# A change to a kernel

A Trainium2 kernel in raw Bass. Each change is traced through the code before it is run; then its result is given, and at the end why.

## The inputs

The reference program's inputs, by name, type and shape:

~~~text
x: float32 [16, 128, 512]
ctx_2048: float32 [16, 128, 512]
L0_xattn_w: float32 [512]
L0_xattn_u: float32 [512]
L0_ffn_gate_w: float32 [8, 512]
L0_ffn_expert_gate_w: float32 [8, 256, 512]
L0_ffn_expert_up_w: float32 [8, 256, 512]
L0_ffn_expert_down_w: float32 [8, 512, 256]
L0_ffn_shared_gate_w: float32 [1024, 512]
L0_ffn_shared_up_w: float32 [1024, 512]
L0_ffn_shared_down_w: float32 [512, 1024]
L0_ffn_shared_expert_gate_w: float32 [1, 512]
~~~

## The kernel

This version passes the check below. Parts that the changes do not touch are left out, as marked.

~~~python
from contextlib import ExitStack
import concourse.bass as bass
from concourse import mybir
F32, F16, I32, U32 = mybir.dt.float32, mybir.dt.float16, mybir.dt.int32, mybir.dt.uint32
ALU, ACT, AX = mybir.AluOpType, mybir.ActivationFunctionType, mybir.AxisListType
ds = bass.ds
P = 128
B, T, H = 16, 128, 512
E, IE, IS, TOPK = 8, 256, 1024, 2
HC = H // P
IC = IE // P
SU = IS // IE
NSLOT = (TOPK * B * T + E * (P - 1)) // P
# ... lines 14 to 19 stand in the diff
XS = 1024.0
EPS = 1e-5
RN = E + 1
SHARED, ROUTER = E, E + 1
S_GU, S_D, TANH, KAPPA, YINV = range(5)
HI_LO = [(0, 0), (0, 1), (1, 0)]
WKV0 = E * UW
SH0 = WKV0 + 4 * 2 * H
N_EXP = SU * B
GATHERS = NB
RESULTS = 4
# ... lines 31 to 34 left out
TOP_STEPS, GATE_STEPS, NORM_STEPS, SCALE_STEPS = 3, 1, 3, 10
CONSTS_FIRST, CONSTS, WKVC = 9, 19, 6
LIST_STEPS, ZEROS, PROBS = 5, 8, 4
PART = B - 3
WAIT_STEPS = 5
def wait_from(eng, sem, value):
    if not (isinstance(value, int) and value <= 0):
        eng.wait_ge(sem, value)
def span(ap, start, n):
    return ap[:, start:start + n] if isinstance(start, int) else ap[:, ds(start, n)]
def rows(dram, t):
    return dram[t * P:(t + 1) * P, :] if isinstance(t, int) else dram[ds(t * P, P), :]
SQUARED_IN = [2] + list(range(3, 2 * E - 2, 2))
def squares_of(i):
    return SQUARED_IN.index(i) if i in SQUARED_IN else None
def turns(turn, first=0):
    for i in range(first, B):
        turn(i, None if i < LAG else i - LAG, squares_of(i), squares_of(i - 1), squares_of(i - 2),
             0 if i == SQUARED_IN[0] + 2 else squares_of(i - 3) or None)
class Link:
    def __init__(self, eng, sem):
        self.eng, self.sem, self.n = eng, sem, 0
    def __call__(self, ins):
        self.n += 1
        ins.then_inc(self.sem, 1)
        self.eng.wait_ge(self.sem, self.n)
def build(nc, x, ctx_t, wu, wr, wgu, wd, out):
    ctx = ExitStack()
    with ctx:
        def sb(name, shape, dt=F32):
            return ctx.enter_context(nc.sbuf_tensor(name, shape, dt))
        def bank(name):
            return ctx.enter_context(nc.psum_tensor(name, [P, 512], F32))
        def sems(names):
            return [ctx.enter_context(nc.semaphore(n)) for n in names.split()]
        xn_dram = nc.dram_tensor("xn_rows", (B * T + P, XW), F32).ap()
        ids_dram = nc.dram_tensor("lists", ((LISTS + 1) * P, LW), I32).ap()
        ids_tiles = ids_dram.rearrange("(r p) a -> r (p a)", p=P)
        wall = sb("wall", [P, SH0 + SU * UW])
        wall16 = wall[:, :].bitcast(F16)
        xt = sb("xt", [P, NX * 2 * H], F16)
        xb, cb = sb("xb", [P, NB * XW]), sb("cb", [P, 2 * H])
        kb, yb, xnb = sb("kb", [P, H]), sb("yb", [P, H]), sb("xnb", [P, H])
# ... lines 78 to 85 stand in the diff
        wkvc, wu_sb = sb("wkvc", [P, 8, HC]), sb("wu_sb", [P, 2 * HC])
        wr_raw, wr_hl = sb("wr_raw", [P, HC * RN]), sb("wr_hl", [P, 2, HC * RN], F16)
        st6, mv, nrm = sb("st6", [P, 2, 6]), sb("mv", [P, 2, 2]), sb("nrm", [P, 2, 4])
        mhalf, warm = sb("mhalf", [P, 1]), sb("warm", [P, 1])
        ssq, ssqe = sb("ssq", [P, 2 * SU]), sb("ssqe", [P, 4])
        scw, scf, sci = sb("scw", [P, 2]), sb("scf", [P, 10]), sb("sci", [P, 9], I32)
        scl = sb("scl", [P, (E + 2) * 5])
        lga, mxa, ix8 = sb("lga", [P, B * RN]), sb("mxa", [P, B * 8]), sb("ix8", [P, 8], U32)
        sg = sb("sg", [P, 1])
        chosen = sb("chosen", [P, TOPK])
        gate = sb("gate", [P, B])
        ones2, mask, pos2 = sb("ones2", [P, TOPK, E]), sb("mask", [P, E], F16), sb("pos2", [P, TOPK, E])
# ... lines 98 to 114 stand in the diff
        ye = [wall[:, SH0 + r * H:SH0 + (r + 1) * H] for r in range(RESULTS)]
        zeros, pad_rows = xb[:, 3 * XW:3 * XW + H], xb[:, 4 * XW:4 * XW + P * LW]
# ... lines 117 to 123 stand in the diff
        xn_st, out_st = sems("xn_st out_st")
        added, waits_rdy = sems("added0 added1 added2 added3"), sems("waits_rdy")[0]
        consts, tables, tables_act = sems("consts tables tables_act")
        stat1, agg1, norm1, k_rdy, k_t, kp1, exps, v1, v2 = sems(
            "stat1 agg1 norm1 k_rdy k_t kp1 exps v1 v2")
        scans, nd, rcp, ymul, y_rdy, y_t, x1_rdy, stat2, agg2, norm2 = sems(
# ... lines 130 to 136 stand in the diff
            "masked ranked listed scattered probs_st weighed rt rt_exp rt_tiles rt_pos pads_rdy may_add")
        ids_zero, ids_zst, ids_ld, ids_f, ids_t, ids_rdy = sems("ids_zero ids_zst ids_ld ids_f ids_t ids_rdy")
        gather = sems("gather0 gather1 gather2 gather3 gather4 gather5")
        g_t, g_hi, g_lo, wr_lo, last_lo, half_rdy, waited = sems("g_t g_hi g_lo wr_lo last_lo half_rdy waited")
        def wkv(t, r, n=1):
            if isinstance(t, int):
                return wall[:, WKV0 + ((t % 2) * 4 + r) * H:WKV0 + ((t % 2) * 4 + r + n) * H]
            return wall[:, ds((t % 2) * (4 * H) + (WKV0 + r * H), n * H)]
# ... lines 145 to 158 left out
        def gate_up(base, lo, c, n=1):
            return split(base, lo * GUW + c * 2 * IE, n * 2 * IE)
        def down(base, lo, c, n=1):
            return split(base, 2 * GUW + lo * DW + c * H, n * H)
        def scale(row, k):
            return span(scl, row * 5 + k, 1)
# ... lines 165 to 171 left out
        def _(sp):
            def load_x(t):
                wait_from(sp, out_st, (t - (NB - 1)) * 16)
                wait_from(sp, x_ld, t * 16)
                if t == 3:
                    sp.wait_ge(ids_zst, ZEROS * 16)
                sp.dma_start(xrow(t), rows(x, t)).then_inc(x_ld, 16)
            def load_ctx(t):
                wait_from(sp, y_rdy, t - 1)
                wait_from(sp, c_ld, t * 16)
                sp.dma_start(part(cb, t), rows(ctx_t, t)).then_inc(c_ld, 16)
            def store_xn(t):
                sp.wait_ge(xn_rdy, t + 1)
                sp.dma_start(rows(xn_dram, t)[:, 0:H], xnb[:]).then_inc(xn_st, 16)
            def store_sum(j):
                sp.wait_ge(dn_free, j + 1)
                wait_from(sp, out_st, j * 16)
                sp.dma_start(rows(out, j), xrow(j)).then_inc(out_st, 16)
            def store_probs(k, first, last):
# ... lines 191 to 206 stand in the diff
            load_ctx(0)
            for s in range(SU):
                sp.dma_start(span(wall, (4 + s) * UW, GUW), wgu[E + s]).then_inc(sh_ld[s], 16)
                sp.dma_start(span(wall, (4 + s) * UW + GUW, DW), wd[E + s]).then_inc(sh_ld[s], 16)
                if s == 0:
                    load_x(1)
                    load_ctx(1)
            load_x(2)
            sp.wait_ge(ids_zero, 2)
            sp.dma_start(xn_dram[PADS:PADS + P, 0:H], zeros).then_inc(ids_zst, 16)
            sp.dma_start(xn_dram[PADS:PADS + P, H:XW], zeros[:, 0:E]).then_inc(ids_zst, 16)
            for r in range(RESULTS):
                sp.dma_start(out[PADS + r * P:PADS + (r + 1) * P, :], zeros).then_inc(ids_zst, 16)
# ... lines 220 to 251 stand in the diff
                    else:
                        earlier = sp.value_load(before_i[0:1, r * NSLOT + j:r * NSLOT + j + 1],
                                                min_val=16, max_val=16 * ((NSLOT + RESULTS - 1) // RESULTS))
                        sp.wait_ge(added[r], earlier)
                        plain(sp, earlier)
                sp.sem_inc(may_add, 1)
            sp.wait_ge(out_st, 16 * B)
            for r in range(RESULTS):
                sp.wait_ge(added[r], 16 * ((NSLOT + RESULTS - 1 - r) // RESULTS))
        @block.gpsimd
        def _(pool):
            link = Link(pool, consts)
            link(pool.memset(ones[:], 1.0))
            link(pool.memset(ident[:], 0.0))
            link(pool.affine_select(out=ident[:], in_=ident[:], compare_op=ALU.not_equal, fill=1.0,
                                    base=0, pattern=[[-1, P]], channel_multiplier=1))
            link(pool.iota(decay[:], [[0, HC], [1, T]], base=0, channel_multiplier=0,
                           allow_small_or_imprecise_dtypes=True))
            for buf in (ssqe, ssq, scf, sci):
                link(pool.memset(buf[:], 0))
            link(pool.memset(mhalf[:], -0.5))
            assert link.n == CONSTS_FIRST
            def other_consts():
                link(pool.memset(all16[:], 1.0))
                link(pool.affine_select(out=tri16[:], in_=all16[:], compare_op=ALU.is_gt, fill=0.0,
                                        base=0, pattern=[[1, P]], channel_multiplier=-1))
                link(pool.iota(toki[:], [[P, B], [0, LW]], base=0, channel_multiplier=1))
                for buf, pattern, channel in ((iota8, [[1, E]], 0), (iotaj, [[1, NSLOT]], 0), (iotap, [[0, 1]], 1),
                                              (starts, [[B * T, E]], 0), (counts, [[B * T, E]], 0),
# ... lines 281 to 287 stand in the diff
                pool.iota(pad_rows.bitcast(I32), [[1, P], [0, LW]], base=PADS, channel_multiplier=0).then_inc(ids_zero, 1)
            def norm(t, k, stats_rdy, steps, used):
                pool.wait_ge(stats_rdy, t + 1)
                wait_from(pool, used, t)
                nc.gpsimd.tensor_scalar(nrm[:, k, 0:1], mv[:, k, 1:2], EPS, None, ALU.add).then_inc(steps, 1)
# ... lines 293 to 311 left out
            def expert_lo(e, k):
# ... lines 313 to 318 left out
                ins = nc.gpsimd.tensor_tensor(lo, span(wall, raw, GUW // 2), hi, ALU.subtract)
                if k == 2:
                    ins.then_inc(w_lo, 1)
            def scales(k, row):
                base = 0 if isinstance(k, int) and k == 0 else k * SCALE_STEPS + 1
                TS, n = nc.gpsimd.tensor_scalar, 0
                def step(ins, wait=True):
                    nonlocal n
                    n += 1
                    ins.then_inc(scale_step, 1)
                    if wait:
                        pool.wait_ge(scale_step, base + n)
# ... lines 331 to 352 left out
            def shared_d_lo(s):
                raw, base = (4 + s) * UW, sh_base(s)
                pool.wait_ge(sh_d_ws, s + 1)
                nc.gpsimd.tensor_tensor(down(base, 1, 0, IC), span(wall, raw + GUW, DW), down(base, 0, 0, IC),
                                        ALU.subtract).then_inc(sh_d_lo, 1)
# ... lines 358 to 374 left out
            def turn(i, j, sq_e, hi_e, ws_e, lo_e):
# ... lines 376 to 413 left out
            pool.indirect_dma_start(ids_back, None, ids_tiles,
                                    bass.IndirectOffsetOnAxis(ap=listi[0:NSLOT, 0:1], axis=0)).then_inc(ids_ld, 16)
# ... lines 416 to 428 left out
            def add_rows(j):
                pool.wait_ge(dn_free, j + (B + 1))
# ... lines 431 to 433 left out
                pool.indirect_dma_start(out, bass.IndirectOffsetOnAxis(ap=idsa[:, j:j + 1], axis=0), ye[j % RESULTS],
                                        None, compute_op=ALU.add).then_inc(added[j % RESULTS], 16)
# ... lines 436 to 443 left out
        def _(act):
            def square(src, junk, n, out1):
                nc.scalar.activation(junk, src, ACT.Square, accum_out=out1).then_inc(sq, 1)
# ... lines 447 to 452 left out
            def first_norm(t):
                act.wait_ge(norm1, (t + 1) * NORM_STEPS)
                wait_from(act, k_t, t)
                nc.scalar.activation(kb[:], xrow(t), ACT.Identity, bias=nrm[:, 0, 3:4],
                                     scale=nrm[:, 0, 2:3]).then_inc(k_rdy, 1)
            def second_norm(t):
# ... lines 459 to 461 left out
                nc.scalar.activation(xnb[:], xrow(t), ACT.Identity, bias=nrm[:, 1, 3:4],
                                     scale=nrm[:, 1, 2:3]).then_inc(xn_rdy, 1)
# ... lines 464 to 469 left out
            def act_hi(t):
                act.wait_ge(xn_t, t + 1)
                if not isinstance(t, int) or t >= NX:
                    act.wait_ge(gu, (t - NX + 1) * SU)
                nc.scalar.activation(xt_row(t, 0), XT[:], ACT.Copy, scale=XS).then_inc(x_hi, 1)
            def router_out(t):
                act.wait_ge(logits, t + 1)
                nc.scalar.activation(lga[:, t * RN:(t + 1) * RN], LG[:, 0:RN], ACT.Copy, scale=scale(ROUTER, YINV)).then_inc(lg_rdy, 1)
                act.wait_ge(lg_rdy, t + 1)
                wait_from(act, gated, t * GATE_STEPS)
                nc.scalar.activation(sg[:], lga[:, t * RN + E:(t + 1) * RN], ACT.Tanh, scale=0.5).then_inc(gate_tanh, 1)
            def probs_exp(k, first, last):
                act.wait_ge(rt, k * PROBS + 1)
                nc.scalar.activation(r_d[:, first * E:last * E], r_d[:, first * E:last * E], ACT.Exp).then_inc(rt_exp, 1)
            def unit_tanh(n, par, row):
                act.wait_ge(gu, n + 1)
                wait_from(act, h_rdy, n - 1)
# ... lines 487 to 495 stand in the diff
                square(span(wall, (4 + s) * UW, GUW), span(wall, sh_base(s), GUW), GUW, ssq[:, s:s + 1])
            def d_square(s):
                square(span(wall, (4 + s) * UW + GUW, DW), span(wall, sh_base(s) + GUW, DW), DW, ssq[:, SU + s:SU + s + 1])
            def shared_gu_hi(s):
                act.wait_ge(scale_step, 2 * SCALE_STEPS + 1)
                nc.scalar.activation(gate_up(sh_base(s), 0, 0, HC), span(wall, (4 + s) * UW, GUW), ACT.Copy,
                                     scale=scale(SHARED, S_GU)).then_inc(sh_gu_hi, 1)
            def shared_d_split(s):
                raw = span(wall, (4 + s) * UW + GUW, DW)
                nc.scalar.activation(down(sh_base(s), 0, 0, IC), raw, ACT.Copy,
                                     scale=scale(SHARED, S_D)).then_inc(sh_d_hi, 1)
                act.wait_ge(sh_d_hi, s + 1)
# ... lines 508 to 514 stand in the diff
                square(span(wall, (e + 1) * UW + k * n, n), junk[:], n, ssqe[:, (0, 2, 1)[k]:(0, 2, 1)[k] + 1])
            def expert_piece(e, k):
                half = GUW // 2
                raw = span(wall, (e + 1) * UW + k % 3 * half, half)
# ... lines 519 to 521 left out
                if k < 3:
                    hi = split(e * UW, k * half, half) if k < 2 else down(e * UW, 0, 0, IC)
                    nc.scalar.activation(hi, raw, ACT.Copy, scale=scale(e, S_GU if k < 2 else S_D)).then_inc(w_hi, 1)
                else:
                    act.wait_ge(w_hi, e * 3 + (2 + k - 3))
                    nc.scalar.activation(raw, raw, ACT.Copy, scale=scale(e, S_GU if k < 5 else S_D)).then_inc(w_ws, 1)
# ... lines 528 to 536 left out
            nc.scalar.activation(wr_hl[:, 0, :], wr_raw[:], ACT.Copy, scale=scale(ROUTER, S_GU)).then_inc(w_hi, 1)
# ... lines 538 to 551 left out
            def turn(i, j, sq_e, hi_e, ws_e, lo_e):
# ... lines 553 to 591 left out
            def gathered_hi(j, r):
                act.wait_ge(g_t, j + 1)
                wait_from(act, gu, N_EXP + j - 1)
                nc.scalar.activation(xe[r][:, 0:H], XT[:], ACT.Copy, scale=XS).then_inc(g_hi, 1)
            n = SU * (B - LAG)
            unit_hi(n - 1, 1)
            second_norm(B - 1)
            unit_tanh(n, 0, SHARED)
            router_out(B - 2)
            act_hi(B - 1)
            unit_hi(n, 0)
            router_out(B - 1)
            unit_tanh(n + 1, 1, SHARED)
            expert_square(E - 1, 0)
            unit_hi(n + 1, 1)
            unit_tanh(n + 2, 0, SHARED)
            expert_square(E - 1, 1)
            expert_square(E - 1, 2)
            unit_hi(n + 2, 0)
            unit_tanh(n + 3, 1, SHARED)
            probs_exp(1, PART, B)
            n = SU * (B - 1)
            unit_hi(n - 1, 1)
            unit_tanh(n, 0, SHARED)
            unit_hi(n, 0)
            unit_tanh(n + 1, 1, SHARED)
            expert_piece(E - 1, 0)
            unit_hi(n + 1, 1)
            unit_tanh(n + 2, 0, SHARED)
            expert_piece(E - 1, 1)
            expert_piece(E - 1, 2)
            unit_hi(n + 2, 0)
            gathered_hi(0, 0)
# ... lines 625 to 633 stand in the diff
                expert_unit(j, j % 2, ahead=j < NSLOT - 1)
            unit_hi(N_EXP + NSLOT - 1, 0)
        @block.tensor
        def _(pe):
            def transposes(dst, src, n, done):
                for c in range(n):
                    ins = nc.tensor.transpose(dst[:, c * P:(c + 1) * P], src[:, c * P:(c + 1) * P], ident[:])
                ins.then_inc(done, 1)
# ... lines 642 to 653 left out
            def router(t, sums_before=None):
# ... lines 655 to 660 left out
                for m in range(3 * HC):
                    c, (xp, wp) = m // 3, HI_LO[m % 3]
                    ins = nc.tensor.matmul(LG[:, 0:RN], span(xt, (t % NX) * (2 * H) + (xp * H + c * P), P),
                                           wr_hl[:, wp, c * RN:(c + 1) * RN], start=m == 0, stop=m == 3 * HC - 1)
                ins.then_inc(logits, 1)
            def sum_squares(k, squares, routed):
# ... lines 667 to 669 left out
                if isinstance(k, int) and k == 1:
                    nc.tensor.matmul(LG[:, 0:2 * SU], ones[:], ssq[:], start=True, stop=True).then_inc(sq_sum, 1)
# ... lines 672 to 674 left out
            def ranks(t, routed=None):
                pe.wait_ge(masked, t * 2 + 2)
                pe.wait_ge(lg_rdy, t + 2 if routed is None else routed)
                nc.tensor.matmul(LG[:, 16:16 + E], tri16[:], mask[:], start=True, stop=True)
                nc.tensor.matmul(LG[:, 16 + E:16 + 2 * E], all16[:], mask[:], start=True, stop=True).then_inc(ranked, 1)
            def products(par, lhs, base, first, last):
                for m in range(first, last):
                    c, (xp, wp) = m // 3, HI_LO[m % 3]
# ... lines 683 to 699 stand in the diff
                wait_from(pe, h_rdy, n - 1)
                products(par, lhs, base, 0, 3)
                if between is not None:
# ... lines 703 to 711 stand in the diff
            def shared_down(j, u):
                return sh_base(u), u == 0, u == SU - 1, j
            def shared_units(j, beside=lambda u: None, between={}, beyond={}):
                lhs = lambda xp, c: span(xt, (j % NX) * (2 * H) + (xp * H + c * P), P)
                pe.wait_ge(x_lo, j + 1)
# ... lines 717 to 728 stand in the diff
            keys_t(0)
            sum_squares(0, 1, 0)
            keys_t(1)
            y_back(0)
            xn_t_(0)
            sum_squares(1, 2 * SU + 1, 0)
# ... lines 735 to 737 left out
            def turn(i, j, sq_e, hi_e, ws_e, lo_e):
# ... lines 739 to 754 left out
            def gathered_t(j, r):
                pe.wait_ge(gather[r], 16 * (j // GATHERS + 1) if isinstance(j, int)
# ... lines 757 to 779 left out
            def lists_t():
                pe.wait_ge(ids_f, 1)
                nc.tensor.transpose(KT[:, 0:NSLOT], ids_float, ident[0:NSLOT, 0:NSLOT]).then_inc(ids_t, 1)
            shared_units(B - LAG, last_of_mix, between={0: third_last_ranks},
                         beyond={1: last_router, 2: last_ranks})
            shared_units(B - LAG + 1, beyond={1: lists_t, 3: lambda: gathered_t(0, 0)})
            def expert_of(j):
                return pe.value_load(span(eidi[0:1, :], j, 1), min_val=0, max_val=E - 1) * UW
            base_of = []
            def next_slot(j):
                base_of.append(expert_of(j))
                if j > 0:
                    gathered_t(j, j % GATHERS)
            def expert_unit(j, ahead=True):
# ... lines 794 to 800 stand in the diff
            pe.wait_ge(w_lo, E - 1)
            pe.wait_ge(rt_pos, 3)
# ... lines 803 to 812 stand in the diff
            def grid(ap):
                return ap.rearrange("p (c t) -> p c t", t=T)
            def keys(t):
                dve.wait_ge(k_t, t + 1)
                wait_from(dve, ymul, t - 1)
                TT(wkv(t, 1), KT[:], growth[:], ALU.subtract).then_inc(kp1, 1)
            def scan_e(t):
                dve.wait_ge(c_ld, t * 16 + 16)
                dve.wait_ge(v1, t + 1)
                nc.vector.tensor_tensor_scan(wkv(t, 0), decay[:], wkv(t, 0), 0.0, ALU.mult, ALU.add).then_inc(scans, 1)
            def scan_ev(t):
                nc.vector.tensor_tensor_scan(wkv(t, 1), decay[:], wkv(t, 1), 0.0, ALU.mult, ALU.add).then_inc(scans, 1)
            def add_now(t):
                dve.wait_ge(scans, t * 2 + 2)
                dve.wait_ge(v2, t + 1)
                now, before = grid(wkv(t, 2, 2))[:, :, 1:T], grid(wkv(t, 0, 2))[:, :, 0:T - 1]
                TT(now, now, before, ALU.add).then_inc(nd, 1)
# ... lines 830 to 846 left out
            def residual_and_stats(t):
                dve.wait_ge(y_t, t + 1)
                TT(xrow(t), YT[:], xrow(t), ALU.add).then_inc(x1_rdy, 1)
# ... lines 850 to 852 left out
            def act_lo(t):
                dve.wait_ge(x_hi, t + 1)
                STT(xt_row(t, 1), XT[:], XS, xt_row(t, 0), ALU.mult, ALU.subtract).then_inc(x_lo, 1)
            def small_steps(t=None, l=None, k=None):
                TS, base = nc.vector.tensor_scalar, None if l is None else l * LIST_STEPS
# ... lines 858 to 860 left out
                if k is not None:
# ... lines 862 to 864 left out
                    if isinstance(k, int) and k == 1:
                        ins = nc.vector.tensor_reduce(scw[:], LG[:, 0:2 * SU].rearrange("p (a s) -> p a s", s=SU),
                                                      AX.X, ALU.max)
                    else:
                        ins = nc.vector.tensor_copy(scw[:], LG[:, 0:2])
                    ins.then_inc(sq_red, 1)
                if l is not None:
                    dve.wait_ge(ranked, l + 1)
                    TT(pos[:], counts[:], LG[:, 16:16 + E], ALU.add).then_inc(listed, 1)
# ... lines 874 to 876 left out
                if k is not None:
                    dve.wait_ge(sq_red, k + 1)
                    TS(sci[:, 0:2], scw[:].bitcast(I32), 23, None, ALU.logical_shift_right).then_inc(exponents, 1)
                if l is not None:
                    dve.wait_ge(listed, base + 1)
                    TT(counts[:], counts[:], LG[:, 16 + E:16 + 2 * E], ALU.add).then_inc(listed, 1)
                    TT(pos2[:], ones2[:], pos[:].unsqueeze(1).to_broadcast([P, TOPK, E]), ALU.mult).then_inc(listed, 1)
                if t is not None:
                    dve.wait_ge(gate_tanh, t + 1)
                    TS(span(gate, t, 1), sg[:], 1.0, half_y[:], ALU.add, ALU.mult).then_inc(gated, 1)
                if k is not None:
                    dve.wait_ge(exponents, k * 3 + 1)
                    TS(sci[:, 2:4], sci[:, 0:2], 1, None, ALU.add).then_inc(exponents, 1)
                if l is not None:
                    dve.wait_ge(listed, base + 3)
                    nc.vector.tensor_reduce(posf[:], pos2[:], AX.X, ALU.add).then_inc(listed, 1)
# ... lines 893 to 899 left out
                if l is not None:
                    dve.wait_ge(listed, base + 4)
                    TS(posi[:, l * TOPK:(l + 1) * TOPK], posf[:], 1.0, None, ALU.mult).then_inc(listed, 1)
            def choices(t):
                dve.wait_ge(top, t * TOP_STEPS + TOP_STEPS)
                wait_from(dve, listed, t * LIST_STEPS)
                TT(ones2[:], iota8[:].unsqueeze(1).to_broadcast([P, TOPK, E]),
                   chosen[:].unsqueeze(2).to_broadcast([P, TOPK, E]), ALU.is_equal).then_inc(masked, 1)
                dve.wait_ge(masked, t * 2 + 1)
                TT(mask[:], ones2[:, 0, :], ones2[:, 1, :], ALU.add).then_inc(masked, 1)
            def shared_gu_lo(s):
                base = sh_base(s)
                dve.wait_ge(sh_gu_hi, s + 1)
                STT(gate_up(base, 1, 0, HC), span(wall, (4 + s) * UW, GUW), scale(SHARED, S_GU),
                    gate_up(base, 0, 0, HC), ALU.mult, ALU.subtract).then_inc(sh_gu_lo, 1)
            def last_expert_lo(k):
                e = E - 1
                if k == 0:
                    dve.wait_ge(w_hi, 3 * E)
                    STT(gate_up(e * UW, 1, 0, HC), span(wall, (e + 1) * UW, GUW), scale(e, S_GU),
                        gate_up(e * UW, 0, 0, HC), ALU.mult, ALU.subtract)
                else:
                    dve.wait_ge(w_hi, 1 + 3 * E)
                    STT(down(e * UW, 1, 0, IC), span(wall, (e + 1) * UW + GUW, DW), scale(e, S_D),
                        down(e * UW, 0, 0, IC), ALU.mult, ALU.subtract).then_inc(last_lo, 1)
            def hidden(n, par, row):
# ... lines 926 to 937 stand in the diff
                STT(xrow(j), DN[:], span(gate, j, 1), xrow(j), ALU.mult, ALU.add).then_inc(dn_free, 1)
            first_stats(0)
            dve.wait_ge(consts, CONSTS_FIRST)
            dve.wait_ge(small_ld, 32)
            link = Link(dve, tables)
            w, u = wu_sb[:, 0:HC], wu_sb[:, HC:2 * HC]
            k_ = [wkvc[:, r, :] for r in range(8)]
            link(nc.vector.tensor_scalar(k_[0], w, 0.0, None, ALU.max))
            link(nc.vector.tensor_scalar(k_[1], k_[0], -1.0, None, ALU.mult))
# ... lines 947 to 973 left out
            STT(wr_hl[:, 1, :], wr_raw[:], scale(ROUTER, S_GU), wr_hl[:, 0, :], ALU.mult,
                ALU.subtract).then_inc(wr_lo, 1)
# ... lines 976 to 982 left out
            def turn(i, j, sq_e, hi_e, ws_e, lo_e):
                n = j * SU
                later = j is not None and j > 0
# ... lines 986 to 989 left out
                if later:
                    hidden_lo(n - 1, 1)
                add_now(i)
                if i >= 3:
                    choices(i - 3)
                hidden(n, 0, SHARED)
# ... lines 996 to 1006 stand in the diff
                hidden(n + 1, 1, SHARED)
                if i == LAG:
                    shared_gu_lo(3)
                if i + 1 < B:
                    keys(i + 1)
                reciprocals(i, 1, 2)
# ... lines 1013 to 1018 stand in the diff
                    nc.vector.tensor_scalar(half_y[:], scale(SHARED, YINV), 0.5, None, ALU.mult).then_inc(half_rdy, 1)
                    dve.wait_ge(half_rdy, 1)
                small_steps(None if i < 2 else i - 2, None if i < 3 else i - 3, None if sq_e is None else sq_e + 2)
                if i == B - 1:
                    choices(B - 3)
                hidden_lo(n + 2, 0)
                hidden(n + 3, 1, SHARED)
            step = Link(dve, rt)
            def logits_off_max(first, last):
                if first == 0:
                    dve.wait_ge(y_rdy, B - 1)
                dve.wait_ge(top, TOP_STEPS * last)
# ... lines 1031 to 1043 left out
            def rows_of_lists():
# ... lines 1045 to 1059 left out
                TS(listi[:], r_of[:, 1:2], iotap[:], float(LISTS), ALU.add, ALU.min).then_inc(rt_pos, 1)
            def experts_of_slots():
# ... lines 1062 to 1065 left out
                nc.vector.tensor_scalar(eidi[:], r_eid, float(E - 1), None, ALU.min).then_inc(rt_pos, 2)
                cmp = r_cmp.rearrange("p (j e) -> p j e", e=E)
                TT(pad_of[:], cmp[:, :, E - 1], own_pads[:, 0:NSLOT], ALU.mult).then_inc(pads_rdy, 1)
            def earlier_adds():
                TS, wait_step = nc.vector.tensor_scalar, Link(dve, waits_rdy)
                cmp = r_cmp.rearrange("p (j e) -> p j e", e=E)
                dve.wait_ge(pads_rdy, 1)
                dve.wait_ge(rt_pos, 3)
                wait_step(TT(cmp, cmp, r_end.unsqueeze(1).to_broadcast([P, NSLOT, E]), ALU.mult))
# ... lines 1075 to 1081 stand in the diff
            turns(turn, LAG)
            def gathered_lo(j, r):
                dve.wait_ge(g_hi, j + 1)
                STT(xe[r][:, H:2 * H], XT[:], XS, xe[r][:, 0:H], ALU.mult, ALU.subtract).then_inc(g_lo, 1)
            n = SU * (B - LAG)
            residual_and_stats(B - 1)
            small_steps(l=B - 3)
            hidden_lo(n - 1, 1)
            hidden(n, 0, SHARED)
            small_steps(t=B - 2)
# ... lines 1092 to 1104 stand in the diff
            logits_off_max(PART, B)
            probabilities(1, PART, B)
            n = SU * (B - 1)
            small_steps(k=E + 1)
            hidden_lo(n - 1, 1)
# ... lines 1110 to 1112 left out
            nc.vector.tensor_copy(ids_float.unsqueeze(2), ids_back.rearrange("r (p a) -> r p a", a=LW)[:, :, 0:1]
                                  ).then_inc(ids_f, 1)
            hidden_lo(n, 0)
            dve.wait_ge(ids_t, 1)
            nc.vector.tensor_copy(idsi[:], KT[:, 0:NSLOT]).then_inc(ids_rdy, 1)
# ... lines 1118 to 1126 stand in the diff
            hidden(n + 3, 1, SHARED)
            expert_at = []
            def expert_rows(j):
                if j >= RESULTS:
                    dve.wait_ge(added[j % RESULTS], 16 * (j // RESULTS))
                dve.wait_ge(weighed, j + 1)
                dve.wait_ge(dn, j + (N_EXP + 1))
                nc.vector.tensor_scalar(ye[j % RESULTS], DN[:], scale(expert_at[j], YINV), span(wsl, j, 1), ALU.mult,
                                        ALU.mult).then_inc(dn_free, 1)
# ... lines 1136 to 1159 stand in the diff
    from concourse.bass_utils import run_bass_kernel_spmd
    def halves(gate, up):
        both = np.stack([gate.reshape(-1, IE, HC, P), up.reshape(-1, IE, HC, P)], axis=1)
        return both.transpose(0, 4, 3, 1, 2).reshape(-1, P, GUW)
    def downs(w):
        return w.reshape(-1, H, IC, P).transpose(0, 3, 2, 1).reshape(-1, P, DW)
# ... lines 1166 to 1185 left out
~~~

## The check

Each version is built for the chip and then run in the instruction-level simulator with its race detector on. The run must end, and the outputs must be finite and agree with the reference within bounds. A version can fail by a data race, a semaphore race, a deadlock, NaN or inf, wrong values, a read of memory that it has not written, or a refusal by the build. The simulator fills memory that was never written with NaN and refuses most reads of bytes that still belong to an earlier tile.

## Change 1, to the kernel above

~~~diff
--- before.py
+++ after.py
@@ -14,6 +14,8 @@
 GUW, DW = HC * 2 * IE, IC * H
 UW = GUW + DW
 LAG = 2
+HX = 3
+PIECES = 6
 NX = LAG + 1
 NB = 6
 SPLIT0 = 1
@@ -78,8 +80,9 @@
         by_time = sb("by_time", [P, 2 * HC * T])
         growth, decay = by_time[:, 0:HC * T], by_time[:, HC * T:2 * HC * T]
         th = [sb(f"th{i}", [P, IE]) for i in range(2)]
-        hb = [sb(f"hb{i}", [P, IE]) for i in range(2)]
-        hx = [sb(f"hx{i}", [P, 2 * IE], F16) for i in range(2)]
+        hb1 = sb("hb1", [P, IE])
+        hr = [sb(f"hr{i}", [P, 2 * IE], F16) for i in range(2)]
+        hx = [sb(f"hx{i}", [P, 2 * IE], F16) for i in range(HX)]
         junk = sb("junk", [P, GUW // 2], mybir.dt.bfloat16)
         ident, ones = sb("ident", [P, P]), sb("ones", [P, P])
         all16, tri16 = sb("all16", [P, P], F16), sb("tri16", [P, P], F16)
@@ -98,17 +101,17 @@
         starts, counts, pos = sb("starts", [P, E]), sb("counts", [P, E]), sb("pos", [P, E])
         posf = sb("posf", [P, TOPK])
         posi, toki, listi = sb("posi", [P, B * TOPK], I32), sb("toki", [P, B * LW], I32), sb("listi", [P, 1], I32)
-        eidi, idsi, wsl = sb("eidi", [P, NSLOT], I32), sb("idsi", [P, NSLOT], I32), sb("wsl", [P, NSLOT])
         iota8, iotaj, iotap = sb("iota8", [P, E]), sb("iotaj", [P, NSLOT]), sb("iotap", [P, 1])
         half_y = sb("half_y", [P, 1])
-        before_i, less_r = sb("before_i", [P, RESULTS * NSLOT], I32), sb("less_r", [P, RESULTS * NSLOT])
-        idsa, own_pads, pad_of = sb("idsa", [P, NSLOT], I32), sb("own_pads", [P, NSLOT + 1]), sb("pad_of", [P, NSLOT])
+        less_r, own_pads = sb("less_r", [P, RESULTS]), sb("own_pads", [P, NSLOT + 1])
         def taken(n, at=[0]):
             at[0] += n
             return cb[:, at[0] - n:at[0]]
         r_d, r_sum, r_inv = taken(B * E), taken(B), taken(B)
         r_cnt, r_tiles, r_end, r_off = taken(E).bitcast(I32), taken(E), taken(E), taken(E)
         r_cmp, r_eid, r_row, r_one, r_of = taken(NSLOT * E), taken(NSLOT), taken(E), taken(E), taken(2)
+        eidi, idsi, idsa, wsl, pad_of = (taken(NSLOT) for _ in range(5))
+        eidi, idsi, idsa, before_i = (a.bitcast(I32) for a in (eidi, idsi, idsa, taken(RESULTS * NSLOT)))
         ids_back, ids_float = by_time[0:NSLOT, 0:P * LW].bitcast(I32), yb[0:NSLOT, 0:P]
         late = [(B - NB + k) % NB for k in range(NB)]
         xg = [xb[:, k * XW:(k + 1) * XW] for k in late]
@@ -117,7 +120,8 @@
         xe = [kb[:, :].bitcast(F16), xnb[:, :].bitcast(F16)]
         KT, YT, XT, LG = bank("KT"), bank("YT"), bank("XT"), bank("LG")
         GU = [bank("GU0"), bank("GU1")]
-        HT, DN = bank("HT"), bank("DN")
+        HB, DN = bank("HB"), bank("DN")
+        hb = [HB[:, 0:IE], hb1[:, :]]
         small_ld, x_ld, c_ld, e_ld = sems("small_ld x_ld c_ld e_ld")
         sh_ld = sems("sh_ld0 sh_ld1 sh_ld2 sh_ld3")
         sh_gu_hi, sh_gu_lo, sh_d_hi, sh_d_ws, sh_d_lo = sems("sh_gu_hi sh_gu_lo sh_d_hi sh_d_ws sh_d_lo")
@@ -130,7 +134,8 @@
             "scans nd rcp ymul y_rdy y_t x1_rdy stat2 agg2 norm2")
         xn_rdy, xn_t, x_hi, x_lo, logits, lg_rdy, gate_tanh, top, gated = sems(
             "xn_rdy xn_t x_hi x_lo logits lg_rdy gate_tanh top gated")
-        gu, tanh, a1, h_rdy, h_t, h_hi, h_lo, dn, dn_free = sems("gu tanh a1 h_rdy h_t h_hi h_lo dn dn_free")
+        gu, tanh, a1, h_rdy, h_hi, h_lo, dn, dn_free = sems("gu tanh a1 h_rdy h_hi h_lo dn dn_free")
+        h_turned = sems("h_turned0 h_turned1 h_turned2")
         sq, sq_sum, sq_red, exponents, scale_step, w_hi, w_ws, w_lo = sems(
             "sq sq_sum sq_red exponents scale_step w_hi w_ws w_lo")
         masked, ranked, listed, scattered, probs_st, weighed, rt, rt_exp, rt_tiles, rt_pos, pads_rdy, may_add = sems(
@@ -191,16 +196,21 @@
                 sp.wait_ge(rt, PROBS * (k + 1))
                 sp.dma_start(xn_dram[first * P:last * P, H:XW].rearrange("(t p) e -> p t e", p=P),
                              r_d[:, first * E:last * E].rearrange("p (t e) -> p t e", e=E)).then_inc(probs_st, 16)
-            def load_expert(e):
-                base = (e + 1) * UW
-                wait_from(sp, e_ld, e * 32)
-                if e >= 2:
-                    sp.wait_ge(sh_gu_lo, SU)
-                    sp.wait_ge(sh_d_lo, SU)
-                src = (wgu[e], wd[e]) if isinstance(e, int) else tuple(
-                    w[ds(e, 1), :, :].rearrange("a p n -> (a p) n") for w in (wgu, wd))
-                sp.dma_start(span(wall, base, GUW), src[0]).then_inc(e_ld, 16)
-                sp.dma_start(span(wall, base + GUW, DW), src[1]).then_inc(e_ld, 16)
+            def load_expert(e, first=0, last=PIECES):
+                base, n = (e + 1) * UW, UW // PIECES
+                if first == 0:
+                    wait_from(sp, e_ld, e * PIECES * 16)
+                    if e >= 2:
+                        sp.wait_ge(sh_gu_lo, SU)
+                        sp.wait_ge(sh_d_lo, SU)
+                for k in range(first, last):
+                    src = wgu[e][:, k * n:(k + 1) * n] if k * n < GUW else wd[e][:, k * n - GUW:(k + 1) * n - GUW]
+                    sp.dma_start(span(wall, base + k * n, n), src).then_inc(e_ld, 16)
+            def turn_hidden(n):
+                sp.wait_ge(h_lo, n + 1)
+                wait_from(sp, dn, n - HX + 1)
+                sp.dma_start(hx[n % HX][:, :].rearrange("p (c t) -> p c t", t=P), hr[n % 2][:],
+                             transpose=True).then_inc(h_turned[n % HX], 16)
             sp.dma_start(wu_sb[:], wu).then_inc(small_ld, 16)
             sp.dma_start(wr_raw[:], wr).then_inc(small_ld, 16)
             load_x(0)
@@ -220,32 +230,63 @@
             sp.dma_start(ids_tiles[0:LISTS, :], pad_rows.bitcast(I32)).then_inc(ids_zst, 16)
             sp.dma_start(ids_tiles[LISTS:LISTS + 1, :], pad_rows[0:1, :].bitcast(I32)).then_inc(ids_zst, 16)
             load_expert(0)
+            for i in range(LAG):
+                if i > 0:
+                    load_ctx(i + 1)
+                    load_expert(1)
+                    store_xn(i - 1)
+                load_x(i + 3)
             def turn(i, j, sq_e, hi_e, ws_e, lo_e):
-                if 0 < i < B - 1:
+                n = j * SU
+                due = squares_of(i + 1) if i + 1 in SQUARED_IN[2:] else squares_of(i + 2) if i + 2 in SQUARED_IN[2:] else None
+                k = PIECES // 2 if i + 1 in SQUARED_IN[2:] else 0
+                def piece(u):
+                    if due is not None:
+                        load_expert(due, k + u, k + u + 1)
+                if j > 0:
+                    turn_hidden(n - 1)
+                if i == LAG:
+                    load_x(i + 3)
+                if i > LAG + 1 and i + 2 < B:
+                    load_x(i + 2)
+                if i < B - 1:
                     load_ctx(i + 1)
-                if i == 1:
-                    load_expert(1)
-                if i + 1 in SQUARED_IN[2:]:
-                    load_expert(squares_of(i + 1))
-                if i > 0:
-                    store_xn(i - 1)
-                if j is not None and j > 0:
+                piece(0)
+                turn_hidden(n)
+                piece(1)
+                turn_hidden(n + 1)
+                store_xn(i - 1)
+                piece(2)
+                turn_hidden(n + 2)
+                if j > 0:
                     store_sum(j - 1)
-                if i + 3 < B:
-                    load_x(i + 3)
                 if i == B - 1:
                     store_probs(0, 0, PART)
-            turns(turn)
+            turns(turn, LAG)
+            n = SU * (B - LAG)
+            turn_hidden(n - 1)
             sp.wait_ge(y_rdy, B)
-            load_expert(E - 1)
+            load_expert(E - 1, 0, 2)
+            turn_hidden(n)
             store_xn(B - 1)
+            load_expert(E - 1, 2, 4)
+            turn_hidden(n + 1)
+            load_expert(E - 1, 4, 6)
+            turn_hidden(n + 2)
             store_sum(B - LAG - 1)
+            turn_hidden(n + 3)
             store_probs(1, PART, B)
-            for j in range(B - LAG, B - 1):
-                store_sum(j)
+            for u in range(3):
+                turn_hidden(n + SU + u)
+            store_sum(B - 2)
+            turn_hidden(N_EXP - 1)
+            turn_hidden(N_EXP)
+            turn_hidden(N_EXP + 1)
             store_sum(B - 1)
             sp.wait_ge(waits_rdy, WAIT_STEPS)
             for j in range(1, NSLOT):
+                if j + 1 < NSLOT:
+                    turn_hidden(N_EXP + j + 1)
                 for r in range(min(j, RESULTS)):
                     if j < RESULTS:
                         sp.wait_ge(added[r], 16)
@@ -281,7 +322,7 @@
                                               (own_pads, [[0, (NSLOT + 1) // RESULTS], [P, RESULTS]], 0)):
                     link(pool.iota(buf[:], pattern, base=0, channel_multiplier=channel,
                                    allow_small_or_imprecise_dtypes=True))
-                link(pool.iota(less_r[:], [[-1, RESULTS], [0, NSLOT]], base=RESULTS - 1, channel_multiplier=0,
+                link(pool.iota(less_r[:], [[-1, RESULTS]], base=RESULTS - 1, channel_multiplier=0,
                                allow_small_or_imprecise_dtypes=True))
                 assert link.n == CONSTS
                 pool.memset(zeros, 0.0).then_inc(ids_zero, 1)
@@ -487,9 +528,10 @@
                 plain(act, n)
                 nc.scalar.activation(th[par][:], GU[par][:, 0:IE], ACT.Tanh, scale=scale(row, TANH)).then_inc(tanh, 1)
             def unit_hi(n, par):
-                act.wait_ge(h_t, n + 1)
-                wait_from(act, dn, n - 1)
-                nc.scalar.activation(hx[par][:, 0:IE], HT[:, 0:IE], ACT.Copy).then_inc(h_hi, 1)
+                act.wait_ge(h_rdy, n + 1)
+                if n >= 2:
+                    act.wait_ge(h_turned[(n - 2) % HX], 16 * ((n - 2) // HX + 1))
+                nc.scalar.activation(hr[par][:, 0:IE], hb[par], ACT.Copy).then_inc(h_hi, 1)
             def gu_square(s):
                 act.wait_ge(sh_ld[s], 32)
                 wait_from(act, sq_sum, 1)
@@ -508,7 +550,7 @@
                 nc.scalar.activation(raw, raw, ACT.Copy, scale=scale(SHARED, S_D)).then_inc(sh_d_ws, 1)
             def expert_square(e, k):
                 if k == 0:
-                    act.wait_ge(e_ld, (e + 1) * 32)
+                    act.wait_ge(e_ld, (e + 1) * PIECES * 16)
                     act.wait_ge(sq_sum, e + 2)
                 act.wait_ge(sq, e * 3 + (2 * SU + 1 + k))
                 n = GUW // 2
@@ -625,9 +667,9 @@
             unit_tanh(n + 3, 1, SHARED)
             def expert_unit(j, r, ahead=True):
                 e = act.value_load(span(eidi[0:1, :], j, 1), min_val=0, max_val=E - 1)
+                unit_hi(N_EXP + j - 1, (N_EXP + 1 + r) % 2)
                 if ahead:
                     gathered_hi(j + 1, 1 - r)
-                unit_hi(N_EXP + j - 1, (N_EXP + 1 + r) % 2)
                 unit_tanh(N_EXP + j, (N_EXP + r) % 2, e)
             act.wait_ge(rt_pos, 3)
             for j in range(NSLOT):
@@ -683,17 +725,13 @@
                     ins = nc.tensor.matmul(GU[par][:], lhs(xp, c), gate_up(base, wp, c), start=m == 0,
                                            stop=m == 3 * HC - 1)
                 return ins
-            def hidden_t(n, par):
-                pe.wait_ge(h_rdy, n + 1)
-                wait_from(pe, h_lo, n)
-                transposes(HT, hb[par], IC, h_t)
-            def down_products(n, par, base, start, stop, sums):
-                pe.wait_ge(h_lo, n + 1)
+            def down_products(n, base, start, stop, sums):
+                pe.wait_ge(h_turned[n % HX], 16 * (n // HX + 1))
                 if start:
                     wait_from(pe, dn_free, sums)
                 for m in range(3 * IC):
                     c, (hp, wp) = m // 3, HI_LO[m % 3]
-                    ins = nc.tensor.matmul(DN[:], hx[par][:, hp * IE + c * P:hp * IE + (c + 1) * P],
+                    ins = nc.tensor.matmul(DN[:], hx[n % HX][:, hp * IE + c * P:hp * IE + (c + 1) * P],
                                            down(base, wp, c), start=start and m == 0, stop=stop and m == 3 * IC - 1)
                 ins.then_inc(dn, 1)
             def unit(n, par, lhs, base, before, between=None, beyond=None):
@@ -703,9 +741,7 @@
                     between()
                 products(par, lhs, base, 3, 6)
                 if before is not None:
-                    down_products(n - 2, par, *before)
-                if not (isinstance(n, int) and n == 0):
-                    hidden_t(n - 1, 1 - par)
+                    down_products(n - HX, *before)
                 if beyond is not None:
                     beyond()
                 products(par, lhs, base, 6, 3 * HC).then_inc(gu, 1)
@@ -717,12 +753,10 @@
                 for u in range(SU):
                     if j == 0:
                         pe.wait_ge(sh_gu_lo, u + 1)
-                    if u >= 2:
-                        before = shared_down(j, u - 2)
-                    else:
-                        before = None if j == 0 else shared_down(j - 1, SU - 2 + u)
-                    if before is not None and SU * j + u - 2 < SU:
-                        pe.wait_ge(sh_d_lo, SU * j + u - 1)
+                    m = SU * j + u - HX
+                    before = shared_down(m // SU, m % SU) if m >= 0 else None
+                    if 0 <= m < SU:
+                        pe.wait_ge(sh_d_lo, m + 1)
                     unit(SU * j + u, u % 2, lhs, sh_base(u), before, between.get(u), beyond.get(u))
                     beside(u)
             pe.wait_ge(consts, CONSTS_FIRST)
@@ -794,7 +828,7 @@
                 r = j % 2
                 if j == 4:
                     pe.wait_ge(last_lo, 1)
-                before = shared_down(B - 1, SU - 2 + j) if j < 2 else (base_of[j - 2], True, True, j + (B - 2))
+                before = shared_down(B - 1, SU - HX + j) if j < HX else (base_of[j - HX], True, True, j - HX + B)
                 pe.wait_ge(g_lo, j + 1)
                 unit(N_EXP + j, r, lambda xp, c: xe[r][:, xp * H + c * P:xp * H + (c + 1) * P], base_of[j], before,
                      (lambda: next_slot(j + 1)) if ahead else None)
@@ -803,10 +837,8 @@
             next_slot(0)
             for j in range(NSLOT):
                 expert_unit(j, ahead=j < NSLOT - 1)
-            n = N_EXP + NSLOT
-            down_products(n - 2, n % 2, base_of[NSLOT - 2], True, True, B + NSLOT - 2)
-            hidden_t(n - 1, (n - 1) % 2)
-            down_products(n - 1, (n - 1) % 2, base_of[NSLOT - 1], True, True, B + NSLOT - 1)
+            for j in range(NSLOT - HX, NSLOT):
+                down_products(N_EXP + j, base_of[j], True, True, B + j)
         @block.vector
         def _(dve):
             TT, STT = nc.vector.tensor_tensor, nc.vector.scalar_tensor_tensor
@@ -926,12 +958,12 @@
                 dve.wait_ge(tanh, n + 1)
                 STT(th[par][:], th[par][:], 1.0, GU[par][:, 0:IE], ALU.add, ALU.mult).then_inc(a1, 1)
                 dve.wait_ge(a1, n + 1)
-                wait_from(dve, h_t, n - 1)
-                STT(hb[par][:], th[par][:], scale(row, KAPPA), GU[par][:, IE:2 * IE], ALU.mult,
+                wait_from(dve, h_hi, n - 1)
+                STT(hb[par], th[par][:], scale(row, KAPPA), GU[par][:, IE:2 * IE], ALU.mult,
                     ALU.mult).then_inc(h_rdy, 1)
             def hidden_lo(n, par):
                 dve.wait_ge(h_hi, n + 1)
-                TT(hx[par][:, IE:2 * IE], HT[:, 0:IE], hx[par][:, 0:IE], ALU.subtract).then_inc(h_lo, 1)
+                TT(hr[par][:, IE:2 * IE], hb[par], hr[par][:, 0:IE], ALU.subtract).then_inc(h_lo, 1)
             def accumulate(j):
                 dve.wait_ge(gated, j * GATE_STEPS + GATE_STEPS)
                 dve.wait_ge(dn, j * SU + SU)
@@ -996,11 +1028,9 @@
                 residual_and_stats(i - 1)
                 if i == LAG:
                     shared_gu_lo(2)
+                hidden_lo(n, 0)
                 if i + 2 < B:
                     first_stats(i + 2)
-                hidden_lo(n, 0)
-                if later:
-                    accumulate(j - 1)
                 if i == B - 1:
                     probabilities(0, 0, PART)
                 reciprocals(i, 0, 1)
@@ -1013,6 +1043,8 @@
                 hidden_lo(n + 1, 1)
                 reciprocals(i, 3, 1)
                 hidden(n + 2, 0, SHARED)
+                if later:
+                    accumulate(j - 1)
                 act_lo(i - 1)
                 if i == 2:
                     dve.wait_ge(scale_step, 2 * SCALE_STEPS + 1)
@@ -1075,7 +1107,7 @@
                 wait_step(nc.vector.tensor_reduce(r_eid, cmp, AX.X, ALU.max))
                 wait_step(TT(before_i[:, :].rearrange("p (r j) -> p r j", r=RESULTS),
                              r_eid.unsqueeze(1).to_broadcast([P, RESULTS, NSLOT]),
-                             less_r[:, :].rearrange("p (r j) -> p r j", r=RESULTS), ALU.add))
+                             less_r[:, :].unsqueeze(2).to_broadcast([P, RESULTS, NSLOT]), ALU.add))
                 wait_step(TS(before_i[:], before_i[:], RESULTS.bit_length() - 1, None, ALU.logical_shift_right))
                 wait_step(TS(before_i[:], before_i[:], 16.0, 16.0, ALU.mult, ALU.max))
                 assert wait_step.n == WAIT_STEPS
@@ -1092,13 +1124,13 @@
             act_lo(B - 1)
             choices(B - 2)
             hidden_lo(n, 0)
-            accumulate(B - LAG - 1)
             hidden(n + 1, 1, SHARED)
             small_steps(t=B - 1, l=B - 2)
             choices(B - 1)
             hidden_lo(n + 1, 1)
             small_steps(l=B - 1)
             hidden(n + 2, 0, SHARED)
+            accumulate(B - LAG - 1)
             rows_of_lists()
             hidden_lo(n + 2, 0)
             hidden(n + 3, 1, SHARED)
@@ -1118,9 +1150,9 @@
             dve.wait_ge(pads_rdy, 1)
             TT(idsa[:], KT[:, 0:NSLOT], pad_of[:], ALU.add).then_inc(ids_rdy, 1)
             hidden(n + 1, 1, SHARED)
-            accumulate(B - 2)
             hidden_lo(n + 1, 1)
             hidden(n + 2, 0, SHARED)
+            accumulate(B - 2)
             earlier_adds()
             hidden_lo(n + 2, 0)
             gathered_lo(0, 0)
@@ -1136,24 +1168,24 @@
             def expert_unit(j, ahead=True):
                 r = j % 2
                 expert_at.append(dve.value_load(span(eidi[0:1, :], j, 1), min_val=0, max_val=E - 1))
+                hidden_lo(N_EXP + j - 1, 1 - r)
                 if ahead:
                     gathered_lo(j + 1, 1 - r)
-                hidden_lo(N_EXP + j - 1, 1 - r)
                 nc.vector.tensor_scalar(span(wsl, j, 1), span(xg[j % GATHERS], expert_at[j] + H, 1), 1.0, None,
                                         ALU.mult).then_inc(weighed, 1)
-                if j == 1:
+                if j == HX - 1:
                     accumulate(B - 1)
-                if j >= 2:
-                    expert_rows(j - 2)
+                if j >= HX:
+                    expert_rows(j - HX)
                 hidden(N_EXP + j, r, expert_at[j])
             dve.wait_ge(rt_pos, 3)
             for j in range(NSLOT):
                 expert_unit(j, ahead=j < NSLOT - 1)
                 if 0 < j < 3:
                     last_expert_lo(j - 1)
-            expert_rows(NSLOT - 2)
             hidden_lo(N_EXP + NSLOT - 1, 0)
-            expert_rows(NSLOT - 1)
+            for j in range(NSLOT - HX, NSLOT):
+                expert_rows(j)
 def kernel(**inputs):
     import numpy as np
     from concourse import bacc
~~~

### Trace

1. Hunks in order.
- Constants: HX=3 and PIECES=6.
- Buffers: hb[1] is hb1 in SBUF, hb[0] is HB[:,0:IE] in the former HT bank; new hr (2) and hx (3), F16.
- eidi, idsi, idsa, wsl, pad_of and before_i move into cb; less_r shrinks to [P,4].
- Semaphores: h_t goes, h_turned0..2 come.
- SP: load_expert in six pieces; turn_hidden, a transposing DMA hr to hx; new prologue, turn and epilogue order.
- Pool: the less_r iota.
- ACT: unit_hi reads hb and writes hr; expert_square waits on `(e + 1) * PIECES * 16`; unit_hi precedes gathered_hi in expert_unit.
- PE: hidden_t goes; the down product lags by HX.
- DVE: hidden and hidden_lo use hb and hr; accumulate and expert_rows move later; less_r is broadcast.

2. Does cb hold the new slices? NSLOT = (4096+1016)//128 = 39. The old slices take 128+16+16+32+312+39+8+8+2 = 561. Five of 39 bring 756, and 4*39 brings 912. cb has 2H = 1024 columns, so it fits. Per partition, hx, hr and hb1 take 3072+2048+1024 = 6144 bytes against 4096 before, while the tensors moved out of their own space and the smaller less_r release more than that.

3. Is the PSUM operand hb[0] legal and ordered? `STT(hb[par], th[par][:], ..., GU[par]...)` has one PSUM tensor input and an F32 PSUM output. hidden_lo reads HB and an SBUF hr, again one PSUM tensor. The PSUM page of the Trainium skill says ScalarE and VectorE on the same bank and quadrant collide, reads included. hidden(2) waits for h_hi >= 1, so unit_hi(0) has finished reading. hidden_lo(0) also waits for h_hi >= 1. unit_hi(2) waits for h_rdy >= 3, and hidden(2) follows hidden_lo(0) on DVE. HB accesses alternate, so the question closes on those waits and, for hidden_lo(0)'s read before hidden(2)'s write on DVE, on hidden(2)'s wait for a1 >= 3.

4. Transpose layout: hr is [128,512] F16, and hx viewed as [p,4,128] receives block c = columns c*128 onward. Blocks 0,1 are hi and 2,3 are lo, matching `hp * IE + c * P`. The skill's DMA page wants 2-byte data, SBUF destination, HWDGE and a partition count that is a multiple of 16; all hold. All these transposes go out from SP, one stream, so the two-stream corruption warning does not apply.

5. Reuse of hr, hx and h_turned. turn_hidden(3) waits for dn >= 1, so down product 0, which waited for h_turned[0] >= 16, has read hx[0]. No two transfers on one h_turned semaphore overlap. unit_hi(2) waits for h_turned[0] >= 16 before rewriting hr[0]; unit_hi(5) waits for h_turned[0] >= 32, the completion of transfer 3. These counts are right.

6. Piece sizes: GUW = 4*512 = 2048, DW = 1024, UW = 3072, n = 512, so four gate/up pieces and two down pieces, 96 on e_ld per expert. SQUARED_IN = [2,3,5,7,9,11,13]. Turn 3 loads pieces 0..2 of expert 2, turn 4 pieces 3..5; turns 11 and 12 do expert 6. Expert 2's first piece waits for sh_gu_lo and sh_d_lo at 4; DVE gives sh_gu_lo(3) in turn 2, while the Pool turn that makes sh_d_lo is left out, so nothing is claimed there.

7. Do the other SP waits inside a turn hold transposes in a cycle? load_ctx(i+1) needs y_rdy >= i. turn_hidden(n) needs hidden_lo(n), which stands behind residual_and_stats(i-1) and its y_t wait, so the context load adds no evident extra dependency. In turn 4, load_x(6) needs out_st >= 16, from store_sum(0) in turn 3. That needs accumulate(0), which needs dn >= 4; product 3 is in unit 6, after turn_hidden(3). That chain advances.

8. Last expert, SP after the turns, n = 56. The order is turn_hidden(55), y_rdy, `load_expert(E - 1, 0, 2)`, turn_hidden(56), store_xn(15), `load_expert(E - 1, 2, 4)`, `turn_hidden(n + 1)`, `load_expert(E - 1, 4, 6)`. So pieces 4 and 5 are issued only after SP passes turn_hidden(57), which waits for `h_lo, n + 1` = 58.

9. Who raises h_lo to 58? Only hidden_lo increments it, once per unit; the 58th is hidden_lo(57), whose wait is h_hi >= 58. Only unit_hi increments h_hi, and the 58th is unit_hi(57).

10. Where does unit_hi(57) stand on ACT? The printed tail with n = 56 reads `unit_hi(n, 0)`, `router_out(B - 1)`, `unit_tanh(n + 1, 1, SHARED)`, `expert_square(E - 1, 0)`, `unit_hi(n + 1, 1)`. No hunk alters that order. expert_square(7,0) has k == 0 and waits for e_ld >= 8*6*16 = 768.

11. Can e_ld reach 768 earlier? Experts 0..6 give 7*96 = 672. Pieces 0..3 of expert 7 give 64, total 736. The missing 32 are pieces 4 and 5, behind turn_hidden(57) on SP. So ACT waits for 768, SP waits for h_lo 58, DVE waits for h_hi 58, and that increment is behind ACT's own wait. In the old order the whole of expert 7 was loaded with no hidden-unit wait in between. No other line increments e_ld or h_hi, and each engine's waits stand in program order, so the cycle is closed on every schedule.

12. Does the same cycle occur for earlier experts? Their sixth piece is issued in the turn before the one whose number is in SQUARED_IN: expert 6 finishes issuing in turn 12, its squares belong to turn 13. It does not follow there. Remaining tail: store_sum(13) needs accumulate(13) after hidden(58), with product 55 in unit 58; that by itself would be in order. expert_rows(j-3) uses expert_at[j-3], and the final loops cover slots 36..38.

13. Weighing: the PSUM move, transposes, semaphore counts and cb packing close on printed lines. The fault is a circular wait among SP, ACT and DVE around expert 7's last two pieces, certain and independent of timing. No printed line shows an earlier failure. The forecast is a hang with e_ld at 736, h_hi and h_lo at 57.

Verdict before the run: it deadlocks (chance of passing: 3 in 100).

### Result

The version deadlocked.

~~~text
DeadlockException: Deadlock detected!
simulate(): machine quiescent with 36 timeline(s) still parked — deadlock:
  core 0 I-13016: parked on SemWait { wait: SyncWait { sync_type: semaphore, id: 155, ant_name: Some("h_hi"), wait_mode: sem_ge_imm, wait_value: Some(58), wait_reg: None }, receive_overhead_ns: 7 }
  core 0 I-2953: parked on SemWait { wait: SyncWait { sync_type: semaphore, id: 172, ant_name: Some("listed"), wait_mode: sem_ge_imm, wait_value: Some(80), wait_reg: None }, receive_overhead_ns: 8 }
  core 0 I-4233: parked on SemWait { wait: SyncWait { sync_type: semaphore, id: 103, ant_name: Some("e_ld"), wait_mode: sem_ge_imm, wait_value: Some(768), wait_reg: None }, receive_overhead_ns: 4 }
  core 0 I-465: parked on SemWait { wait: SyncWait { sync_type: semaphore, id: 156, ant_name: Some("h_lo"), wait_mode: sem_ge_imm, wait_value: Some(58), wait_reg: None }, receive_overhead_ns: 0 }
[cut]
~~~

## Trying a fix

Steps 8 to 11 found this ring: h_hi 58 is DVE's wait, e_ld 768 ACT's, h_lo 58 SP's; listed 80 is downstream. One repair is to issue pieces 4 and 5 before turn_hidden(57); turn_hidden(56) needs only unit_hi(56), ahead of the square, so it can stay.

~~~diff
--- before.py
+++ after.py
@@ -270,7 +270,6 @@
             turn_hidden(n)
             store_xn(B - 1)
-            load_expert(E - 1, 2, 4)
+            load_expert(E - 1, 2, 6)
             turn_hidden(n + 1)
-            load_expert(E - 1, 4, 6)
             turn_hidden(n + 2)
             store_sum(B - LAG - 1)
~~~

All six pieces are issued once SP passes y_rdy 16, turn_hidden(56) and xn_rdy 16, none of which needs expert_square(7,0). Then e_ld reaches 768, and unit_hi(57) can follow. Total bytes and increments stay the same, and y_rdy 16 still guards the target columns. The printed expert tail traces without another ring, but the run never reached it, so a hidden race or left-out wait is the remaining risk. Chance of passing: 82 in 100.

The patched version passed the check.

The run confirms that the order ends and gives values within bounds; the patched version was not run on a chip. The patch cures the fault and gives up only the spreading of pieces 4 and 5 behind `turn_hidden(57)`. The try's "needs only unit_hi(56)" is false: by `wait_from(sp, dn, n - HX + 1)`, `turn_hidden(56)` also waits for `dn` 54, which product 53 in unit 56 gives.

## Why change 1 failed

The rule comes from the code: each engine's waits block what follows in its stream, so a consumer's full-count wait may not stand ahead of work that the issuer needs before the last increment. Before the change SP issued all of expert 7 right after the `y_rdy` wait, with no hidden-unit wait in between. A chip would hang too (not run); the Trainium skill's hang page lists unsatisfiable semaphore waits as a cause.

The trace in hindsight. The trace's forecast was right, by the real cause, and steps 8 to 11 decided it.

One clause of step 2 is false: by their shapes the moved tensors release 5*156 + 624 = 1404 bytes and less_r 608, together 2012, which is 36 less than the 2048 added, not more; both versions were built all the same. Step 12's timing holds only for experts 2 to 6, as experts 0 and 1 are loaded whole before the mixed turns. Neither slip touches the cycle.

Step 6 left the Pool turn open; SP's park behind all the mixed turns shows that those loads and transposes do not deadlock. Step 12's later tail was reached only by the patched version, whose order there is the same, and it passed.

To carry over. When one load is cut into pieces and new blocking waits are put between them on the issuing queue, check that no wait between pieces depends on work that the consumer of the whole load has queued behind its full-count wait.
